# A change to a kernel

A Trainium2 kernel in raw Bass. Each change is traced through the code before it is run; then its result is given, and at the end why.

## The inputs

From the reference program:

~~~python
kernel_name = 'mk_prb_d2_jaxref_r4_50a30c'
~~~

The reference program's inputs, by name, type and shape:

~~~text
L0_attn_x: float32 [1, 4096, 256]
L0_attn_w_qkv: float32 [768, 256]
L0_attn_w_out: float32 [256, 256]
L0_attn_b_out: float32 [256]
L0_attn_proj: float32 [8, 32, 128]
L0_ffn_weight: float32 [256, 256]
L0_ffn_bias: float32 [256]
L1_attn_Wq: float32 [256, 256]
L1_attn_bq: float32 [256]
L1_attn_Wk: float32 [256, 256]
L1_attn_bk: float32 [256]
L1_attn_Wv: float32 [256, 256]
L1_attn_bv: float32 [256]
L1_attn_Wo: float32 [256, 256]
L1_attn_bo: float32 [256]
L1_attn_W1: float32 [256, 1024]
L1_attn_b1: float32 [1024]
L1_attn_W2: float32 [1024, 256]
L1_attn_b2: float32 [256]
L1_attn_g1: float32 [256]
L1_attn_beta1: float32 [256]
L1_attn_g2: float32 [256]
L1_attn_beta2: float32 [256]
L1_ffn_Wfc_s: float32 [256, 1024]
L1_ffn_bfc_s: float32 [1024]
L1_ffn_Wproj_s: float32 [1024, 256]
L1_ffn_bproj_s: float32 [256]
L1_ffn_Wr: float32 [256, 8]
L1_ffn_Wfc: float32 [8, 256, 1024]
L1_ffn_bfc: float32 [8, 1024]
L1_ffn_Wproj: float32 [8, 1024, 256]
L1_ffn_bproj: float32 [8, 256]
~~~

## The kernel

This version passes the check below. Parts that the changes do not touch are left out, as marked.

~~~python
from contextlib import ExitStack
import concourse.bass as bass
from concourse import mybir
f32 = mybir.dt.float32
bf16 = mybir.dt.bfloat16
u32 = mybir.dt.uint32
ALU = mybir.AluOpType
ACT = mybir.ActivationFunctionType
AX = mybir.AxisListType
P = 128
N_TOK = 4096
D = 256
DC = D // P
BLK = 512
NB = N_TOK // BLK
TPB = BLK // P
EPS = 1e-5
H0, HD0, F0 = 8, 32, 128
WIN = 32
QB = 32
FP6_MAX = 7.5
H1, HD1 = 16, 16
HG = 4
NG = H1 // HG
PARTS = 3
# ... lines 26 to 32 stand in the diff
HC = HID // P
NE = 8
def semaphores(nc, ctx, phase, names):
    return {n: ctx.enter_context(nc.semaphore(f"{phase}_{n}")) for n in names.split()}
class Chain:
    def __init__(self, eng, sem):
        self.eng, self.sem, self.base, self.n = eng, sem, 0, 0
    def step(self, ins):
        self.n += 1
        ins.then_inc(self.sem, 1)
        self.eng.wait_ge(self.sem, self.base + self.n)
    def mark(self, ins):
        self.n += 1
        ins.then_inc(self.sem, 1)
def wait_alone(eng, sem, value, spare):
    eng.wait_ge(sem, value)
    eng.sem_inc(spare, 1)
def start_at_one(eng, *sems):
    for s in sems:
        eng.sem_inc(s, 1)
# ... lines 53 to 56 left out
BANKS = 4
FRONT_CHAIN = 58
def front(nc, io, scr):
    with ExitStack() as ctx:
        def sb(name, shape, dt=f32):
            return ctx.enter_context(nc.sbuf_tensor("f_" + name, shape, dt))
        S = semaphores(nc, ctx, "f", "w_load x_load x2_load tab_load consts ident_ok "
                 "chain pchain a_filled a_drained d_filled d_drained "
# ... lines 65 to 87 left out
        X = sb("X", [P, TPB, D])
# ... lines 89 to 99 left out
        QP = sb("QP", [P, H0, 2, BLK])
# ... lines 101 to 110 left out
        parts = sb("parts", [P, PARTS, 4, BLK], bf16)
# ... lines 112 to 127 left out
        D_V, D_WIN, D_ATT, D_OUT, D_GATE, D_QK, D_VA = 0, 2, 10, 14, 16, 18, 26
# ... lines 129 to 131 left out
        def _(sp):
# ... lines 133 to 156 left out
            def rows(t, i):
                return t[bass.ds(i * BLK, BLK), :].rearrange("(t p) c -> p t c", p=P)
            with sp.Fori(0, NB) as i:
                sp.wait_ge(S["xn_ready"], i * TPB + 1)
                sp.dma_start(X[:], rows(io["x"], i)).then_inc(S["x_load"], 16)
# ... lines 162 to 164 left out
                sp.dma_start(tab[:], io["rope"][:, :, bass.ds(i * BLK, BLK)]).then_inc(S["tab_load"], 16)
# ... lines 166 to 169 left out
                sp.dma_start(scr["xn1T"][:, bass.ds(i * BLK, BLK)].rearrange("(c p) n -> p c n", p=P),
                             xn1T[:]).then_inc(S["store_t"], 16)
                sp.wait_ge(S["gates_ready"], i + 1)
                sp.dma_start(scr["gates"][bass.ds(i * BLK, BLK), :].rearrange("(t p) c -> p t c", p=P),
                             gates[:]).then_inc(S["store_g"], 16)
                sp.wait_ge(S["d_drained"], i * D_USES + BANKS + D_USES)
                sp.dma_start(scr["va"][bass.ds(i * BLK, BLK), :].rearrange("(t p) c -> p t c", p=P),
                             va[:].rearrange("p t h e -> p t (h e)")).then_inc(S["store_v"], 16)
                wait_alone(sp, S["lo_ready"], (i + 1) * 4 + 1, S["spare"])
                for n, name in enumerate(("qparts", "kparts")):
                    for r in range(PARTS):
                        sp.dma_start(
                            scr[name][r, :, bass.ds(i * BLK, BLK)].rearrange("(c p) n -> p c n", p=P),
# ... lines 183 to 189 left out
        def _(pool):
            c = Chain(pool, S["pchain"])
            nc.gpsimd.memset(projp[:], 0.0).then_inc(S["consts"], 1)
            c.step(nc.gpsimd.memset(ident[:], 0.0))
            c.step(nc.gpsimd.affine_select(out=ident[:], in_=ident[:], compare_op=ALU.not_equal, fill=1.0,
                                           base=0, pattern=[[-1, P]], channel_multiplier=1))
            c.step(nc.gpsimd.memset(winmask[:], 1.0))
            wv3 = winmask[:].rearrange("p (w e) -> p w e", e=WIN)
            c.step(nc.gpsimd.affine_select(out=wv3, in_=wv3, compare_op=ALU.is_ge, fill=0.0,
                                           base=0, pattern=[[-WIN, P // WIN], [0, WIN]], channel_multiplier=1))
            c.step(nc.gpsimd.affine_select(out=wv3, in_=wv3, compare_op=ALU.is_ge, fill=0.0,
                                           base=WIN - 1, pattern=[[WIN, P // WIN], [0, WIN]], channel_multiplier=-1))
# ... lines 202 to 206 left out
            with pool.Fori(0, NB) as i:
                c.base, c.n = 7 + i * 2, 0
# ... lines 209 to 214 left out
                for m in range(4):
                    pool.wait_ge(S["hi_ready"], i * 4 + m + 1)
                    nc.gpsimd.tensor_tensor(rc[:, m, :], rc[:, m, :], parts[:, 0, m, :], ALU.subtract).then_inc(S["r1_ready"], 1)
                for m in range(4):
                    pool.wait_ge(S["mid_ready"], i * 4 + m + 1)
                    nc.gpsimd.tensor_tensor(parts[:, 2, m, :], rc[:, m, :], parts[:, 1, m, :], ALU.subtract).then_inc(S["lo_ready"], 1)
        @block.scalar
        def _(act):
            act.sem_inc(S["a_drained"], BANKS)
            act.sem_inc(S["feat"], 2)
# ... lines 225 to 227 left out
            with act.Fori(0, NB) as i:
# ... lines 229 to 239 left out
                for u in range(2 * H0):
                    act.wait_ge(S["a_filled"], fil + A_FEAT + u + 1)
                    act.wait_ge(S["feat"], i * 2 * H0 + u + 1)
                    nc.scalar.activation(E[:, u % 2, :], abank(DC + A_FEAT + u), ACT.Exp)
# ... lines 244 to 249 left out
                nc.scalar.activation(gt[1][:], gt[0][:], ACT.Exp).then_inc(S["gate_e_out"], 1)
                for k in range(DC):
                    act.wait_ge(S["a_filled"], fil + A_ZT + k + 1)
                    nc.scalar.activation(zT[:, k, :], abank(DC + A_ZT + k), ACT.Identity,
                                         bias=be1c[:, k:k + 1], scale=g1c[:, k:k + 1]).then_inc(S["a_drained"], 1)
# ... lines 255 to 262 left out
        def _(dve):
            c = Chain(dve, S["chain"])
            V = nc.vector
            dve.sem_inc(S["d_drained"], BANKS)
            def fp6(src, dst, t1, t2, n):
# ... lines 268 to 270 left out
                c.step(V.tensor_reduce(sc[:, 0:g], s3, AX.X, ALU.max, apply_absolute_value=True))
# ... lines 272 to 281 left out
            def norm(src, dst, k, i):
                for t in range(TPB):
                    c.mark(V.bn_stats(st[:, t, :], src[:, t, :]))
                wait_alone(dve, S["chain"], c.base + c.n, S["spare"])
                for t in range(TPB):
                    c.mark(V.bn_aggr(mv[:, t, :], st[:, t, :]))
                dve.wait_ge(S["chain"], c.base + c.n)
# ... lines 289 to 300 left out
            with dve.Fori(0, NB) as i:
                c.base, c.n = pre + i * FRONT_CHAIN, 0
                dfil = i * D_USES
                dve.wait_ge(S["x_load"], 16 * i + 16)
                for ins in norm(X, XN, 0, i):
# ... lines 306 to 318 left out
                for h in range(H0):
                    dve.wait_ge(S["d_filled"], dfil + D_WIN + h + 1)
                    m3 = winmask[:].unsqueeze(1).to_broadcast([P, TPB, P])
                    V.tensor_tensor(SW[:, h, :, :], dbank(D_WIN + h).rearrange("p (t k) -> p t k", t=TPB), m3,
                                    ALU.mult).then_inc(S["d_drained"], 1)
                for k in range(DC):
# ... lines 325 to 327 left out
                    V.tensor_tensor(attT[:, k, :], dbank(D_ATT + 2 * k), rden[:, k, :], ALU.mult).then_inc(S["d_drained"], 2)
# ... lines 329 to 349 left out
                c.step(V.tensor_reduce(g1s[0][:], lg, AX.X, ALU.max))
                V.tensor_tensor(gt[0][:], lg, bcast(g1s[0][:], NE), ALU.subtract).then_inc(S["d_drained"], 2)
                dve.wait_ge(S["gate_e_out"], i + 1)
                c.step(V.tensor_reduce(g1s[0][:], gt[1][:], AX.X, ALU.add))
                c.step(V.reciprocal(g1s[0][:], g1s[0][:]))
                c.step(V.tensor_tensor(gt[1][:], gt[1][:], bcast(g1s[0][:], NE), ALU.mult))
                for k, (src, one) in enumerate(((gt[1], gt[2]), (gt[3], gt[4]))):
                    c.step(V.tensor_reduce(g1s[1][:], src[:], AX.X, ALU.max))
                    c.step(V.tensor_tensor(one[:], src[:], bcast(g1s[1][:], NE), ALU.is_equal))
                    c.step(V.tensor_tensor(one[:], one[:], idxkey[:], ALU.mult))
                    c.step(V.tensor_reduce(g1s[2][:], one[:], AX.X, ALU.max))
                    c.step(V.tensor_tensor(one[:], one[:], bcast(g1s[2][:], NE), ALU.is_equal))
                    if k == 0:
                        c.step(V.scalar_tensor_tensor(gt[3][:], one[:], -2.0, src[:], ALU.mult, ALU.add))
                c.step(V.tensor_tensor(gt[2][:], gt[2][:], gt[4][:], ALU.add))
                c.step(V.tensor_tensor(gt[2][:], gt[2][:], gt[1][:], ALU.mult))
                c.step(V.tensor_reduce(g1s[1][:], gt[2][:], AX.X, ALU.add))
                c.step(V.reciprocal(g1s[1][:], g1s[1][:]))
                dve.wait_ge(S["store_g"], i * 16 + 1)
                V.tensor_tensor(gates[:], gt[2][:], bcast(g1s[1][:], NE), ALU.mult).then_inc(S["gates_ready"], 1)
                dve.wait_ge(S["tab_load"], 16 * i + 16)
                for m in range(4):
                    for s in range(2):
# ... lines 373 to 379 left out
                        V.scalar_tensor_tensor(dst, dbank(u), bqk[:, 2 * m + s:2 * m + s + 1], tab[:, s, :],
                                               ALU.add, ALU.mult).then_inc(S["d_drained"], 1)
# ... lines 382 to 390 left out
        def _(pe):
            T = nc.tensor
            pe.wait_ge(S["ident_ok"], 1)
            pe.wait_ge(S["wq_ready"], 1)
            for k in range(DC):
                pe.wait_ge(S["a_drained"], k + 1)
                for o in range(DC):
                    last = T.transpose(abank(k)[:, o * P:(o + 1) * P], wraw[:, o, k * P:(k + 1) * P], ident[:])
                last.then_inc(S["a_filled"], 1)
            with pe.Fori(0, NB) as i:
                abase, dbase = i * A_USES + DC, i * D_USES
                def transposes(src, use, k):
                    pe.wait_ge(S["a_drained"], abase + use + k + 1)
                    for t in range(TPB):
                        last = T.transpose(abank(DC + use + k)[:, t * P:(t + 1) * P], src[:, t, k * P:(k + 1) * P], ident[:])
                    last.then_inc(S["a_filled"], 1)
# ... lines 407 to 412 left out
                for m in range(2 * DC):
# ... lines 414 to 416 left out
                    for k in range(DC):
                        last = T.matmul(abank(DC + A_QK + m), wqkv[:, k, m * P:(m + 1) * P], xnT[:, k, :],
                                        start=k == 0, stop=k == DC - 1)
                    last.then_inc(S["a_filled"], 1)
                for t in range(TPB):
                    if t % 2 == 0:
                        pe.wait_ge(S["d_drained"], dbase + D_V + t // 2 + 1)
                    for k in range(DC):
                        last = T.matmul(dbank(D_V + t // 2)[:, t % 2 * D:(t % 2 + 1) * D], xnT[:, k, t * P:(t + 1) * P],
                                        wqkv[:, k, 2 * D:3 * D], start=k == 0, stop=k == DC - 1)
                    if t % 2:
                        last.then_inc(S["d_filled"], 1)
                for u in range(2 * H0):
# ... lines 430 to 433 left out
                    T.matmul(abank(DC + A_FEAT + u), projp[:, h, :], qkT[:, DC * s + h // 4, :],
                             start=True, stop=True).then_inc(S["a_filled"], 1)
                for h in range(H0):
                    pe.wait_ge(S["d_drained"], dbase + D_WIN + h + 1)
                    pe.wait_ge(S["feat"], i * 2 * H0 + 2 + 2 * h + 2)
                    for t in range(TPB):
                        last = T.matmul(dbank(D_WIN + h)[:, t * P:(t + 1) * P], QP[:, h, 1, t * P:(t + 1) * P],
                                        QP[:, h, 0, t * P:(t + 1) * P], start=True, stop=True)
                    last.then_inc(S["d_filled"], 1)
                pe.wait_ge(S["d_drained"], dbase + BANKS + D_WIN + H0)
                for k in range(DC):
                    pe.wait_ge(S["d_drained"], dbase + D_ATT + 2 * k + 2)
                    for s in range(2):
                        for t in range(TPB):
                            for j in range(4):
                                h = 4 * k + j
                                lhs = ones32[:] if s else v0[:, t, h * HD0:(h + 1) * HD0]
                                last = T.matmul(dbank(D_ATT + 2 * k + s)[j * HD0:(j + 1) * HD0, t * P:(t + 1) * P],
                                                lhs, SW[:, h, t, :], start=True, stop=True)
                        last.then_inc(S["d_filled"], 1)
                for t in range(TPB):
# ... lines 455 to 458 left out
                    for k in range(DC):
                        T.matmul(dbank(D_OUT + t // 2)[:, t % 2 * D:(t % 2 + 1) * D], attT[:, k, t * P:(t + 1) * P],
                                 wout[:, k, :], start=k == 0, stop=False)
                    for k in range(DC):
                        last = T.matmul(dbank(D_OUT + t // 2)[:, t % 2 * D:(t % 2 + 1) * D], xdT[:, k, t * P:(t + 1) * P],
                                        wdT[:, k, :], start=False, stop=k == DC - 1)
                    if t % 2:
                        last.then_inc(S["d_filled"], 1)
# ... lines 467 to 471 left out
                for t in range(TPB):
                    for k in range(DC):
                        last = T.matmul(dbank(D_GATE)[:, t * NE:(t + 1) * NE], xn1T[:, k, t * P:(t + 1) * P], wr[:, k, :],
                                        start=k == 0, stop=k == DC - 1)
                last.then_inc(S["d_filled"], 2)
# ... lines 477 to 479 left out
                for m in range(4):
                    for s in range(2):
# ... lines 482 to 486 left out
                        for k in range(DC):
                            last = T.matmul(dbank(u), wqk[:, k, w0:w0 + P], zT[:, k, :], start=k == 0, stop=k == DC - 1)
                        last.then_inc(S["d_filled"], 1)
                for t in range(TPB):
                    if t % 2 == 0:
                        pe.wait_ge(S["d_drained"], dbase + D_VA + t // 2 + 1)
                    for k in range(DC):
                        last = T.matmul(dbank(D_VA + t // 2)[:, t % 2 * D:(t % 2 + 1) * D], zT[:, k, t * P:(t + 1) * P],
                                        wv[:, k, :], start=k == 0, stop=k == DC - 1)
                    if t % 2:
                        last.then_inc(S["d_filled"], 1)
def layouts(a):
# ... lines 499 to 501 left out
    col = lambda v: c(v.reshape(-1, P).T)
# ... lines 503 to 509 left out
    return {
        "x": c(a["L0_attn_x"].reshape(N_TOK, D)),
        "wqkvT": c(a["L0_attn_w_qkv"].T), "woutT": c(a["L0_attn_w_out"].T),
# ... lines 513 to 519 left out
        "rope": c(rope), "idxkey": np.tile(np.arange(NE, 0, -1, dtype=np.float32), TPB),
        "Wo": a["L1_attn_Wo"], "bo": a["L1_attn_bo"],
        "W1": a["L1_attn_W1"], "b1c": col(a["L1_attn_b1"]), "W2": a["L1_attn_W2"], "b2": a["L1_attn_b2"],
        "g2c": col(a["L1_attn_g2"]), "be2c": col(a["L1_attn_beta2"]),
        "Wfc_s": a["L1_ffn_Wfc_s"], "bfc_s": col(a["L1_ffn_bfc_s"]),
        "Wproj_s": a["L1_ffn_Wproj_s"], "bproj_s": a["L1_ffn_bproj_s"],
        "Wfc": a["L1_ffn_Wfc"], "bfc": c(a["L1_ffn_bfc"].reshape(NE, HC, P).transpose(2, 0, 1)),
        "Wproj": a["L1_ffn_Wproj"], "bproj": a["L1_ffn_bproj"],
    }
def scratch(nc):
    def dram(name, shape, dt=f32):
        return nc.dram_tensor("scr_" + name, shape, dt).ap()
    return {
        "resid": dram("resid", (N_TOK, D)), "xn1": dram("xn1", (N_TOK, D)), "xn1T": dram("xn1T", (D, N_TOK)),
        "gates": dram("gates", (N_TOK, NE)), "va": dram("va", (N_TOK, H1 * 2 * HD1)),
# ... lines 535 to 543 stand in the diff
            return ctx.enter_context(nc.sbuf_tensor("a_" + name, shape, dt))
# ... lines 545 to 587 stand in the diff
                    rows = slice(HD1 * r, HD1 * (r + 1))
                    heads = slice(G * HG * HD1, (G + 1) * HG * HD1)
                    for b in range(NB):
                        sp.dma_start(QS[j][rows, b * HG * BLK:(b + 1) * HG * BLK].rearrange("e (h n) -> e h n", h=HG),
                                     scr["qparts"][Q_PART[r], heads, b * BLK:(b + 1) * BLK].rearrange(
                                         "(h e) n -> e h n", e=HD1)).then_inc(load[j], 16)
                    sp.dma_start(KS[j][rows, :, :], scr["kparts"][K_PART[r], heads, :].rearrange(
                        "(h e) n -> e h n", e=HD1)).then_inc(load[j], 16)
                w = HG * 2 * HD1
                sp.dma_start(VG[j][:], scr["va"][:, G * w:(G + 1) * w].rearrange(
                    "(k p) c -> p k c", p=P)).then_inc(load[j], 16)
            def store_negmax(n, j, b):
# ... lines 600 to 731 stand in the diff
def tail(nc, io, scr):
    with ExitStack() as ctx:
        acc = ctx.enter_context(nc.sbuf_tensor("t_acc", [P, NB * TPB, D], f32))
        xT = ctx.enter_context(nc.sbuf_tensor("t_xT", [P, DC, N_TOK], f32))
        gates = ctx.enter_context(nc.sbuf_tensor("t_gates", [P, NB * TPB, NE], f32))
        xT_load = ctx.enter_context(nc.semaphore("t_xT_load"))
        feed_forward(nc, io, scr, acc, xT, gates, xT_load)
        experts(nc, io, acc, xT, gates, xT_load)
def feed_forward(nc, io, scr, acc, xT, gates, xT_load):
    with ExitStack() as ctx:
        def sb(name, shape, dt=f32):
            return ctx.enter_context(nc.sbuf_tensor("p_" + name, shape, dt))
        S = semaphores(nc, ctx, "p", "w_load in_load pchain chain ident_ok a_filled a_drained d_filled d_drained "
                 "rstd_in rstd_out z_ready acc_done spare")
        wo = sb("wo", [P, DC, D])
# ... lines 747 to 771 left out
        A_ATT, A_Z, A_H = 0, DC, 2 * DC
# ... lines 773 to 782 left out
        def _(sp):
            start_at_one(sp, S["acc_done"])
            def rows(t, i):
                return t[bass.ds(i * BLK, BLK), :].rearrange("(t p) c -> p t c", p=P)
            for dst, src in weights:
                sp.dma_start(dst, src).then_inc(S["w_load"], 16)
            with sp.Fori(0, NB) as i:
# ... lines 790 to 796 left out
        def _(pool):
            nc.gpsimd.memset(ident[:], 0.0).then_inc(S["pchain"], 1)
            pool.wait_ge(S["pchain"], 1)
            nc.gpsimd.affine_select(out=ident[:], in_=ident[:], compare_op=ALU.not_equal, fill=1.0,
                                    base=0, pattern=[[-1, P]], channel_multiplier=1).then_inc(S["ident_ok"], 1)
            nc.gpsimd.memset(mhalf[:], -0.5).then_inc(S["pchain"], 1)
            pool.wait_ge(S["pchain"], 2)
            with pool.Fori(0, NB) as i:
# ... lines 805 to 807 left out
        def _(act):
            act.sem_inc(S["a_drained"], BANKS)
            act.wait_ge(S["w_load"], 16 * len(weights))
            with act.Fori(0, NB) as i:
# ... lines 812 to 815 left out
                for k in range(DC):
                    act.wait_ge(S["a_filled"], fil + A_Z + k + 1)
                    nc.scalar.activation(zT[:, k, :], abank(A_Z + k), ACT.Identity,
                                         bias=be2c[:, k:k + 1], scale=g2c[:, k:k + 1]).then_inc(S["a_drained"], 1)
# ... lines 820 to 824 left out
        def _(dve):
            V = nc.vector
            c = Chain(dve, S["chain"])
            dve.sem_inc(S["d_drained"], BANKS)
            dve.wait_ge(S["w_load"], 16 * len(weights))
            with dve.Fori(0, NB) as i:
                c.base, c.n = i * FF_CHAIN, 0
# ... lines 832 to 844 left out
                wait_alone(dve, S["chain"], c.base + c.n, S["spare"])
                for t in range(TPB):
                    c.mark(V.bn_aggr(mv[:, t, :], st[:, t, :]))
                dve.wait_ge(S["chain"], c.base + c.n)
                V.tensor_scalar(ve[:], mv[:, :, 1], EPS, None, ALU.add).then_inc(S["rstd_in"], 1)
                dve.wait_ge(S["rstd_out"], i + 1)
                for t in range(TPB):
                    V.tensor_scalar(Y[:, t, :], Y[:, t, :], mv[:, t, 0:1], rstd[:, t:t + 1],
                                    ALU.subtract, ALU.mult).then_inc(S["z_ready"], 1)
                for u in range(2):
                    dve.wait_ge(S["d_filled"], i * FF_D_USES + D_W2 + u + 1)
                    dst = acc[:, bass.ds(i * TPB + 2 * u, 2), :]
# ... lines 857 to 862 left out
        def _(pe):
            T = nc.tensor
            pe.wait_ge(S["ident_ok"], 1)
            pe.wait_ge(S["w_load"], 16 * len(weights))
            with pe.Fori(0, NB) as i:
                abase, dbase = i * FF_A_USES, i * FF_D_USES
                def transposes(src, use, k):
                    pe.wait_ge(S["a_drained"], abase + use + k + 1)
                    for t in range(TPB):
                        last = T.transpose(abank(use + k)[:, t * P:(t + 1) * P], src[:, t, k * P:(k + 1) * P], ident[:])
                    last.then_inc(S["a_filled"], 1)
# ... lines 874 to 877 left out
                for t in range(TPB):
                    if t % 2 == 0:
                        pe.wait_ge(S["d_drained"], dbase + D_WO + t // 2 + 1)
                    for k in range(DC):
                        last = T.matmul(dbank(D_WO + t // 2)[:, t % 2 * D:(t % 2 + 1) * D], attT[:, k, t * P:(t + 1) * P],
                                        wo[:, k, :], start=k == 0, stop=k == DC - 1)
                    if t % 2:
                        last.then_inc(S["d_filled"], 1)
# ... lines 886 to 888 left out
                for m in range(HC):
# ... lines 890 to 892 left out
                    for k in range(DC):
                        last = T.matmul(abank(A_H + m), w1[:, k, m * P:(m + 1) * P], zT[:, k, :],
                                        start=k == 0, stop=k == DC - 1)
                    last.then_inc(S["a_filled"], 1)
                pe.wait_ge(S["a_drained"], abase + BANKS + A_H + HC)
                for t in range(TPB):
                    if t % 2 == 0:
                        pe.wait_ge(S["d_drained"], dbase + D_W2 + t // 2 + 1)
                    for k in range(HC):
                        last = T.matmul(dbank(D_W2 + t // 2)[:, t % 2 * D:(t % 2 + 1) * D], hT[:, k, t * P:(t + 1) * P],
                                        w2[:, k, :], start=k == 0, stop=k == HC - 1)
                    if t % 2:
                        last.then_inc(S["d_filled"], 1)
def experts(nc, io, acc, xT, gates, xT_load):
    with ExitStack() as ctx:
        def sb(name, shape, dt=f32):
            return ctx.enter_context(nc.sbuf_tensor("m_" + name, shape, dt))
        S = semaphores(nc, ctx, "m", "load0 load1 up_done hid_ready down_done down_read acc_done out_store spare")
        load = (S["load0"], S["load1"])
        WF = [sb(f"WF{j}", [P, DC, HID]) for j in range(2)]
        WP = [sb(f"WP{j}", [P, HC, D]) for j in range(2)]
# ... lines 914 to 917 left out
        UP = ctx.enter_context(nc.psum_tensor("m_up", [P, BANKS, BLK], f32))
        DN = ctx.enter_context(nc.psum_tensor("m_dn", [P, BANKS, BLK], f32))
        LOADS = 4
        block = ctx.enter_context(nc.Block())
        @block.sync
        def _(sp):
            start_at_one(sp, S["hid_ready"], S["down_read"], S["acc_done"])
            def fetch(j, wf, wp, bf, bp):
                sp.dma_start(WF[j][:], wf.rearrange("(c p) n -> p c n", p=P)).then_inc(load[j], 16)
                sp.dma_start(WP[j][:], wp.rearrange("(c p) n -> p c n", p=P)).then_inc(load[j], 16)
                sp.dma_start(BF[j][:], bf).then_inc(load[j], 16)
                sp.dma_start(BP[j][:], bp.partition_broadcast(P)).then_inc(load[j], 16)
            def fetch_routed(j, e):
                one = bass.ds(e, 1)
# ... lines 932 to 936 left out
            with sp.Fori(0, NE // 2 - 1) as g:
# ... lines 938 to 945 left out
            with sp.Fori(0, NB) as b:
                sp.wait_ge(S["acc_done"], (NE * NB + b + 1) * TPB + 1)
                sp.dma_start(io["out"][bass.ds(b * BLK, BLK), :].rearrange("(t p) c -> p t c", p=P),
                             acc[:, bass.ds(b * TPB, TPB), :]).then_inc(S["out_store"], 16)
# ... lines 950 to 953 left out
        def _(pe):
            T = nc.tensor
            pe.wait_ge(xT_load, 32)
            def expert(j, e):
                with pe.Fori(0, NB) as b:
                    n = n_of(e, b)
                    def up(m):
# ... lines 961 to 964 left out
                        for k in range(DC):
                            last = T.matmul(UP[:, m % BANKS, :], WF[j][:, k, m * P:(m + 1) * P],
                                            xT[:, k, bass.ds(b * BLK, BLK)], start=k == 0, stop=k == DC - 1)
                        last.then_inc(S["up_done"], 1)
                    def down(m):
                        pe.wait_ge(S["hid_ready"], n * HC + m + 1 + 1)
                        for t in range(TPB):
                            if m == 0:
                                pe.wait_ge(S["down_read"], n * TPB + 1)
                            last = T.matmul(DN[:, t, 0:D], hT[:, m, t * P:(t + 1) * P], WP[j][:, m, :],
                                            start=m == 0, stop=m == HC - 1)
                            if m == HC - 1:
                                last.then_inc(S["down_done"], 1)
# ... lines 978 to 982 left out
            with pe.Fori(0, NE // 2) as g:
                for j in range(2):
                    wait_alone(pe, load[j], (g + 1) * 16 * LOADS, S["spare"])
                    expert(j, 2 * g + j)
            pe.wait_ge(load[0], (NE // 2 + 1) * 16 * LOADS)
            expert(0, NE)
        @block.scalar
        def _(act):
# ... lines 991 to 997 left out
            with act.Fori(0, NE // 2) as g:
                for j in range(2):
                    wait_alone(act, load[j], (g + 1) * 16 * LOADS, S["spare"])
                    expert(j, 2 * g + j)
            act.wait_ge(load[0], (NE // 2 + 1) * 16 * LOADS)
            expert(0, NE)
        @block.vector
        def _(dve):
            V = nc.vector
            dve.wait_ge(xT_load, 32)
            def expert(j, e, routed):
                with dve.Fori(0, NB) as b:
                    n = n_of(e, b)
                    for t in range(TPB):
# ... lines 1012 to 1015 left out
                        if routed:
                            g = gates[:, bass.ds(b * TPB + t, 1), bass.ds(e, 1)].rearrange("p o c -> p (o c)")
                            V.scalar_tensor_tensor(a, tmp[:, t % 2, :], g, a, ALU.mult, ALU.add).then_inc(S["acc_done"], 1)
                        else:
                            V.tensor_tensor(a, tmp[:, t % 2, :], a, ALU.add).then_inc(S["acc_done"], 1)
            with dve.Fori(0, NE // 2) as g:
                for j in range(2):
                    wait_alone(dve, load[j], (g + 1) * 16 * LOADS, S["spare"])
                    expert(j, 2 * g + j, True)
            dve.wait_ge(load[0], (NE // 2 + 1) * 16 * LOADS)
# ... lines 1026 to 1043 left out
~~~

## The check

Each version is built for the chip and then run in the instruction-level simulator with its race detector on. The run must end, and the outputs must be finite and agree with the reference within bounds. A version can fail by a data race, a semaphore race, a deadlock, NaN or inf, wrong values, a read of memory that it has not written, or a refusal by the build. The simulator fills memory that was never written with NaN and refuses most reads of bytes that still belong to an earlier tile. The race detector takes semaphore waits and drains, with what follows from them, as order. Queue order serves between TensorE's matmuls and transposes, except in the row-tile case below; on another engine it does not order a compute instruction's write after an earlier compute instruction's read, whatever the distance. It also counts as data races, when nothing orders them, two engines on one PSUM bank and 32-partition quadrant, reads included; two matmuls from different row tiles of one tiling mode into one bank and quadrant; and two Pool instructions in which different Q7 cores both read or both write the same 16 partitions, the cores being counted from each operand's start partition. A wait on an engine's compute instruction covers its earlier compute instructions. Most reads of SBUF or PSUM bytes last written under another tensor's name are refused, padding included.

## Change 1, to the kernel above

~~~diff
--- before.py
+++ after.py
@@ -26,7 +26,6 @@
 Q_PART = (0, 0, 1, 1, 0, 2)
 K_PART = (0, 1, 0, 1, 2, 0)
 ROWS = HD1 * len(Q_PART)
-STACK = ROWS + PARTS
 KT = N_TOK // P
 KB = N_TOK // BLK
 HID = 1024
@@ -535,9 +534,25 @@
         "qparts": dram("qparts", (PARTS, D, N_TOK), bf16), "kparts": dram("kparts", (PARTS, D, N_TOK), bf16),
         "att": dram("att", (N_TOK, D)),
     }
-NM = HG * TPB * KB
-MAX_UNITS = 28
+SHIFTS = 2
+STACK = ROWS + SHIFTS
+CHUNKS = HG * KT
+PERIODS = (CHUNKS + 2) // 3
+GROUPS = 2 * PERIODS - 1
+PAIRS = HG * TPB * KB // 2
+LEAD = 12
+TURN_OUT = 2
+TURN_MAX = 39
+EVENTS = PAIRS + 2
+HEAD_EVENTS = PAIRS + 1 + LEAD
+RING = 12
 SOFT_SCALE = float(HD1) ** -0.5
+def pairs_by(p):
+    return PAIRS * p // PERIODS
+def group_of(chunk):
+    return chunk // 3 * 2 + (chunk % 3 == 2)
+def weigh_at(u):
+    return (HG * u + HG - 1) // 3 + 1
 def attention(nc, io, scr):
     with ExitStack() as ctx:
         def sb(name, shape, dt=f32):
@@ -545,43 +560,46 @@
         def pb(name, shape, dt=f32):
             return ctx.enter_context(nc.psum_tensor("a_" + name, shape, dt))
         S = semaphores(nc, ctx, "a", "load0 load1 ones_ok ident_ok pchain chain qk_done exp_done av_done o_copied "
-                 "chunk_done chunk_max negmax_ready negmaxT_done negmaxT_copied negmax_load outT_done "
+                 "mp_full mp_free negmax_ready negmaxT_copied negmax_load "
                  "normed att_store spare")
         load = (S["load0"], S["load1"])
         LOADS = (NB + 1) * len(Q_PART) + 1
         KS = [sb(f"KS{j}", [STACK, HG, N_TOK], bf16) for j in range(2)]
         QS = [sb(f"QS{j}", [STACK, NB * HG * BLK], bf16) for j in range(2)]
         VG = [sb(f"VG{j}", [P, KT, HG * 2 * HD1]) for j in range(2)]
-        PT = sb("PT", [P, 2, HG, BLK])
-        MX = sb("MX", [P, NM])
+        PT = sb("PT", [P, RING, BLK])
+        MX = sb("MX", [P, PAIRS])
         neg = sb("neg", [P, HG * TPB])
-        negparts = sb("negparts", [P, PARTS, HG * TPB], bf16)
-        negT = sb("negT", [PARTS * HG * TPB, P], bf16)
+        negparts = sb("negparts", [P, SHIFTS, HG * TPB], bf16)
+        negT = sb("negT", [SHIFTS * HG * TPB, P], bf16)
         OS = sb("OS", [P, BLK])
         rd = sb("rd", [P, TPB, HG])
         AO = sb("AO", [P, TPB, HG * HD1])
         identf = sb("identf", [P, P])
         identb = sb("identb", [P, P], bf16)
-        ST = pb("ST", [P, HG, BLK])
-        MP = pb("MP", [P, 2, BLK])
+        STA = pb("STA", [P, 2, BLK])
+        STB = pb("STB", [P, BLK])
+        MP = pb("MP", [P, 2, 2, BLK])
         OT = pb("OT", [P, BLK])
-        TR = pb("TR", [P, BLK])
-        negT_ps = TR[:].bitcast(bf16)[0:PARTS * HG * TPB, 0:P]
+        def negT_ps(slot):
+            return MP[:, slot, 0, :].bitcast(bf16)[0:SHIFTS * HG * TPB, 0:P]
         block = ctx.enter_context(nc.Block())
         @block.gpsimd
         def _(pool):
             for j in range(2):
                 nc.gpsimd.memset(KS[j][ROWS:STACK, :, :], 1.0).then_inc(S["ones_ok"], 1)
                 pool.wait_ge(S["ones_ok"], j + 1)
+            nc.gpsimd.memset(OS[:], 1.0).then_inc(S["pchain"], 1)
             nc.gpsimd.memset(identf[:], 0.0).then_inc(S["pchain"], 1)
-            pool.wait_ge(S["pchain"], 1)
+            pool.wait_ge(S["pchain"], 2)
             nc.gpsimd.affine_select(out=identf[:], in_=identf[:], compare_op=ALU.not_equal, fill=1.0,
                                     base=0, pattern=[[-1, P]], channel_multiplier=1).then_inc(S["pchain"], 1)
-            pool.wait_ge(S["pchain"], 2)
+            pool.wait_ge(S["pchain"], 3)
             nc.gpsimd.tensor_copy(identb[:], identf[:]).then_inc(S["ident_ok"], 1)
         @block.sync
         def _(sp):
-            start_at_one(sp, S["o_copied"], S["normed"], S["av_done"], S["outT_done"], S["att_store"])
+            start_at_one(sp, S["normed"])
+            sp.sem_inc(S["att_store"], 17)
             def load_group(G):
                 j = G % 2
                 for r in range(len(Q_PART)):
@@ -600,132 +618,223 @@
                 sp.wait_ge(S["negmaxT_copied"], n + 1)
                 sp.dma_start(QS[j][ROWS:STACK, bass.ds(b * HG * BLK, HG * BLK)], negT[:]).then_inc(S["negmax_load"], 16)
             def store_out(n, G, b):
-                sp.wait_ge(S["normed"], n + 1 + 1)
+                sp.wait_ge(S["normed"], n + 2 + 1)
                 sp.dma_start(scr["att"][bass.ds(b * BLK, BLK), G * HG * HD1:(G + 1) * HG * HD1].rearrange(
                     "(t p) c -> p t c", p=P), AO[:]).then_inc(S["att_store"], 16)
             load_group(0)
             load_group(1)
             store_negmax(0, 0, 0)
             for G in range(NG):
+                n = G * NB
+                if G:
+                    store_out(n - 1, G - 1, NB - 1)
                 if 1 <= G < NG - 1:
-                    sp.wait_ge(S["av_done"], G * NB * KT + 1)
+                    sp.wait_ge(S["av_done"], (n + 1) * KT)
                     load_group(G + 1)
-                with sp.Fori(0, NB - 1) as b:
-                    store_negmax(G * NB + b + 1, G % 2, b + 1)
-                    store_out(G * NB + b, G, b)
+                store_negmax(n + 1, G % 2, 1)
+                with sp.Fori(1, NB - 1) as b:
+                    store_out(n + b - 1, G, b - 1)
+                    store_negmax(n + b + 1, G % 2, b + 1)
+                store_out(n + NB - 2, G, NB - 2)
                 if G < NG - 1:
-                    store_negmax((G + 1) * NB, 1 - G % 2, 0)
-                store_out(G * NB + NB - 1, G, NB - 1)
-            sp.wait_ge(S["att_store"], NG * NB * 16 + 1)
+                    store_negmax(n + NB, 1 - G % 2, 0)
+            store_out(NG * NB - 1, NG - 1, NB - 1)
+            sp.wait_ge(S["att_store"], NG * NB * 16 + 17)
         @block.tensor
         def _(pe):
             T = nc.tensor
-            def max_chunk(n, j, b, m):
-                h, t, kb = m // (TPB * KB), m // KB % TPB, m % KB
-                pe.wait_ge(S["chunk_max"], n * NM + max(m - 1, 0))
-                T.matmul(MP[:, m % 2, :], QS[j][0:ROWS, bass.ds((b * HG + h) * BLK + t * P, P)],
-                         KS[j][0:ROWS, h, kb * BLK:(kb + 1) * BLK], start=True, stop=True).then_inc(S["chunk_done"], 1)
-            def negmax_transpose(n):
+            def room(e):
+                pe.wait_ge(S["mp_free"], e + 1)
+            def max_pair(e, slot, j, b, x):
+                h, t, kb = x // (TPB * KB // 2), x // (KB // 2) % TPB, x % (KB // 2) * 2
+                room(e)
+                for i in range(2):
+                    last = T.matmul(MP[:, slot, i, :], QS[j][0:ROWS, bass.ds((b * HG + h) * BLK + t * P, P)],
+                                    KS[j][0:ROWS, h, (kb + i) * BLK:(kb + i + 1) * BLK], start=True, stop=True)
+                last.then_inc(S["mp_full"], 1)
+            def negmax_transpose(e, slot, n):
+                room(e)
                 wait_alone(pe, S["negmax_ready"], n + 1, S["spare"])
-                T.transpose(negT_ps, negparts[:].rearrange("p r c -> p (r c)"), identb[:]).then_inc(S["negmaxT_done"], 1)
+                T.transpose(negT_ps(slot), negparts[:].rearrange("p r c -> p (r c)"), identb[:]).then_inc(S["mp_full"], 1)
+            def out_transpose(e, slot, n):
+                room(e)
+                pe.wait_ge(S["o_copied"], n + 1)
+                for t in range(TPB):
+                    last = T.transpose(MP[:, slot, 0, t * P:(t + 1) * P], OS[:, t * P:(t + 1) * P], identf[:])
+                last.then_inc(S["mp_full"], 1)
+            def score(n, j, b, p, wide):
+                for i in range(2 if wide else 1):
+                    c = 3 * p + (i if wide else 2)
+                    u, h = c // HG, c % HG
+                    last = T.matmul(STA[:, i, :] if wide else STB[:], KS[j][:, h, u * P:(u + 1) * P],
+                                    QS[j][:, bass.ds((b * HG + h) * BLK, BLK)], start=True, stop=True)
+                last.then_inc(S["qk_done"], 1)
+            def score_first(n, j, b):
+                pe.wait_ge(S["negmax_load"], 16 * (n + 1))
+                pe.wait_ge(S["exp_done"], n * GROUPS + 2)
+                score(n, j, b, 0, True)
+                score(n, j, b, 0, False)
             def weigh(n, j, u):
-                pe.wait_ge(S["exp_done"], 2 * (n * KT + u + 1))
+                pe.wait_ge(S["exp_done"], n * GROUPS + 2 + group_of(HG * u + HG - 1) + 1)
                 if u == 0:
                     pe.wait_ge(S["o_copied"], n + 1)
                 for h in range(HG):
                     w = slice(h * 2 * HD1, (h + 1) * 2 * HD1)
-                    last = T.matmul(OT[w, :], VG[j][:, u, w], PT[:, u % 2, h, :], start=u == 0, stop=u == KT - 1)
+                    last = T.matmul(OT[w, :], VG[j][:, u, w], PT[:, (HG * u + h) % RING, :], start=u == 0, stop=u == KT - 1)
                 last.then_inc(S["av_done"], 1)
-            def one_block(G, b, ahead):
-                n, j, m = G * NB + b, G % 2, 0
-                pe.wait_ge(S["negmax_load"], 16 * (n + 1))
-                for u in range(KT):
-                    until = min(NM, (u + 1) * NM // MAX_UNITS)
-                    for half in range(2):
-                        if u:
-                            pe.wait_ge(S["exp_done"], 2 * (n * KT + u) - 1 + half)
-                        for h in (2 * half, 2 * half + 1):
-                            last = T.matmul(ST[:, h, :], KS[j][:, h, u * P:(u + 1) * P],
-                                            QS[j][:, bass.ds((b * HG + h) * BLK, BLK)], start=True, stop=True)
-                        last.then_inc(S["qk_done"], 1)
-                        if ahead:
-                            stop = until if half else (m + until) // 2
-                            while m < stop:
-                                max_chunk(n + 1, *ahead, m)
-                                m += 1
-                    if u:
-                        weigh(n, j, u - 1)
-                    if ahead and u == KT - 2:
-                        negmax_transpose(n + 1)
+            def one_block(G, b, next1, next2):
+                n, j, k = G * NB + b, G % 2, 0
+                done = {weigh_at(u): u for u in range(KT - 1)}
+                for p in range(PERIODS):
+                    if p:
+                        pe.wait_ge(S["exp_done"], n * GROUPS + 2 + 2 * (p - 1) + 1)
+                        score(n, j, b, p, True)
+                    for x in range(pairs_by(p), pairs_by(p + 1)):
+                        if x == pairs_by(p) + 1 and p in done:
+                            weigh(n, j, done[p])
+                        e = HEAD_EVENTS + n * EVENTS + k
+                        if x < PAIRS - LEAD and next1:
+                            max_pair(e, (HEAD_EVENTS + k) % 2, *next1, x + LEAD)
+                        if x >= PAIRS - LEAD and next2:
+                            max_pair(e, (HEAD_EVENTS + k) % 2, *next2, x - PAIRS + LEAD)
+                        k += 1
+                    if p in done and pairs_by(p + 1) < pairs_by(p) + 2:
+                        weigh(n, j, done[p])
+                    if p == TURN_OUT:
+                        out_transpose(HEAD_EVENTS + n * EVENTS + k, (HEAD_EVENTS + k) % 2, n)
+                        k += 1
+                    if p == TURN_MAX:
+                        if next1:
+                            negmax_transpose(HEAD_EVENTS + n * EVENTS + k, (HEAD_EVENTS + k) % 2, n + 1)
+                        k += 1
+                    if p and p < PERIODS - 1:
+                        pe.wait_ge(S["exp_done"], n * GROUPS + 2 + 2 * (p - 1) + 2)
+                        score(n, j, b, p, False)
+                if next1:
+                    score_first(n + 1, *next1)
                 weigh(n, j, KT - 1)
-                pe.wait_ge(S["o_copied"], n + 1 + 1)
-                pe.wait_ge(S["normed"], n + 1)
-                if ahead:
-                    pe.wait_ge(S["negmaxT_copied"], n + 2)
-                for t in range(TPB):
-                    last = T.transpose(TR[:, t * P:(t + 1) * P], OS[:, t * P:(t + 1) * P], identf[:])
-                last.then_inc(S["outT_done"], 1)
             pe.wait_ge(S["ident_ok"], 1)
             pe.wait_ge(S["ones_ok"], 2)
             pe.wait_ge(load[0], LOADS * 16)
-            for m in range(NM):
-                max_chunk(0, 0, 0, m)
-            negmax_transpose(0)
+            for x in range(PAIRS):
+                max_pair(x, x % 2, 0, 0, x)
+            negmax_transpose(PAIRS, PAIRS % 2, 0)
+            for x in range(LEAD):
+                max_pair(PAIRS + 1 + x, (PAIRS + 1 + x) % 2, 0, 1, x)
+            score_first(0, 0, 0)
             for G in range(NG):
-                with pe.Fori(0, NB - 1) as b:
-                    one_block(G, b, (G % 2, b + 1))
-                if G < NG - 1:
-                    pe.wait_ge(load[1 - G % 2], LOADS * 16 * ((G + 1) // 2 + 1))
-                    one_block(G, NB - 1, (1 - G % 2, 0))
-                else:
-                    one_block(G, NB - 1, None)
+                j, last = G % 2, G == NG - 1
+                with pe.Fori(0, NB - 2) as b:
+                    one_block(G, b, (j, b + 1), (j, b + 2))
+                if not last:
+                    pe.wait_ge(load[1 - j], LOADS * 16 * ((G + 1) // 2 + 1))
+                one_block(G, NB - 2, (j, NB - 1), None if last else (1 - j, 0))
+                one_block(G, NB - 1, None if last else (1 - j, 0), None if last else (1 - j, 1))
+            e = HEAD_EVENTS + NG * NB * EVENTS
+            out_transpose(e, e % 2, NG * NB)
         @block.scalar
         def _(act):
-            with act.Fori(0, NG * NB) as n:
-                for u in range(KT):
-                    for half in range(2):
-                        act.wait_ge(S["qk_done"], 2 * (n * KT + u) + half + 1)
-                        if half == 0:
-                            act.wait_ge(S["av_done"], n * KT + max(u - 1, 0) + 1)
-                        nc.scalar.activation(PT[:, u % 2, 2 * half:2 * half + 2, :], ST[:, 2 * half:2 * half + 2, :],
-                                             ACT.Exp, scale=SOFT_SCALE).then_inc(S["exp_done"], 1)
-                act.wait_ge(S["av_done"], (n + 1) * KT + 1)
-                act.wait_ge(S["outT_done"], n + 1)
+            act.sem_inc(S["exp_done"], 2)
+            act.sem_inc(S["av_done"], KT)
+            act.sem_inc(S["o_copied"], 1)
+            def exps(n, p, wide):
+                g = 2 * p + (not wide)
+                c = 3 * p + (0 if wide else 2)
+                last = c + (1 if wide else 0)
+                act.wait_ge(S["qk_done"], n * GROUPS + g + 1)
+                if last >= RING:
+                    act.wait_ge(S["av_done"], (n + 1) * KT + (last - RING) // HG + 1)
+                else:
+                    before = max((x + CHUNKS - CHUNKS % RING if x < CHUNKS % RING else x + CHUNKS - CHUNKS % RING - RING) // HG
+                                 for x in range(c, last + 1))
+                    act.wait_ge(S["av_done"], n * KT + before + 1)
+                if wide:
+                    nc.scalar.activation(PT[:, c % RING:c % RING + 2, :], STA[:], ACT.Exp,
+                                         scale=SOFT_SCALE).then_inc(S["exp_done"], 1)
+                else:
+                    nc.scalar.activation(PT[:, c % RING, :], STB[:], ACT.Exp, scale=SOFT_SCALE).then_inc(S["exp_done"], 1)
+            def one_block(n, more):
+                for p in range(1, PERIODS):
+                    exps(n, p, True)
+                    if p < PERIODS - 1:
+                        exps(n, p, False)
+                if more:
+                    exps(n + 1, 0, True)
+                    exps(n + 1, 0, False)
+                act.wait_ge(S["av_done"], (n + 2) * KT)
+                act.wait_ge(S["mp_full"], HEAD_EVENTS + n * EVENTS + pairs_by(TURN_OUT + 1) + 1)
                 nc.scalar.copy(OS[:], OT[:]).then_inc(S["o_copied"], 1)
+            exps(0, 0, True)
+            exps(0, 0, False)
+            with act.Fori(0, NG * NB - 1) as n:
+                one_block(n, True)
+            one_block(NG * NB - 1, False)
         @block.vector
         def _(dve):
             V = nc.vector
             c = Chain(dve, S["chain"])
-            FIRST, STEPS = 6, 7
-            def maxima(n, base):
-                c.base, c.n = base, 0
-                for m in range(NM):
-                    dve.wait_ge(S["chunk_done"], n * NM + m + 1)
-                    V.reduce_max(MX[:, m:m + 1], MP[:, m % 2, :], AX.X).then_inc(S["chunk_max"], 1)
-                dve.wait_ge(S["chunk_max"], (n + 1) * NM)
-                c.step(V.reduce_max(neg[:], MX[:].rearrange("p (c k) -> p c k", k=KB), AX.X))
-                c.step(V.tensor_scalar(neg[:], neg[:], -1.0, None, ALU.mult))
-                for r in range(PARTS - 1):
-                    c.step(V.tensor_copy(negparts[:, r, :], neg[:]))
-                    c.step(V.tensor_tensor(neg[:], neg[:], negparts[:, r, :], ALU.subtract))
-                V.tensor_copy(negparts[:, PARTS - 1, :], neg[:]).then_inc(S["negmax_ready"], 1)
-                dve.wait_ge(S["negmaxT_done"], n + 1)
-                V.tensor_copy(negT[:], negT_ps).then_inc(S["negmaxT_copied"], 1)
-            def normalise(n):
-                dve.wait_ge(S["outT_done"], n + 1 + 1)
-                o4 = TR[:].rearrange("p (t h e) -> p t h e", t=TPB, h=HG)
+            FIRST, STEPS = 3, 4
+            dve.sem_inc(S["mp_free"], 2)
+            def maximum(e, slot, x):
+                dve.wait_ge(S["mp_full"], e + 1)
+                V.reduce_max(MX[:, x:x + 1], MP[:, slot, :, :].rearrange("p a n -> p (a n)"), AX.X).then_inc(S["mp_free"], 1)
+            def shifts(n, e):
+                dve.wait_ge(S["mp_free"], e + 2)
+                dve.wait_ge(S["negmaxT_copied"], n + 1)
+                c.step(V.tensor_reduce(neg[:], MX[:].rearrange("p (c k) -> p c k", k=KB // 2), AX.X, ALU.max, negate=True))
+                c.step(V.tensor_copy(negparts[:, 0, :], neg[:]))
+                c.step(V.tensor_tensor(neg[:], neg[:], negparts[:, 0, :], ALU.subtract))
+                V.tensor_copy(negparts[:, 1, :], neg[:]).then_inc(S["negmax_ready"], 1)
+            def spread(n, e, slot):
+                dve.wait_ge(S["mp_full"], e + 1)
+                dve.wait_ge(S["negmax_load"], n * 16 + 1)
+                V.tensor_copy(negT[:], negT_ps(slot)).then_inc(S["negmaxT_copied"], 1)
+                dve.wait_ge(S["negmaxT_copied"], n + 1 + 1)
+                dve.sem_inc(S["mp_free"], 1)
+            def normalise(n, e, slot):
+                dve.wait_ge(S["mp_full"], e + 1)
+                o4 = MP[:, slot, 0, :].rearrange("p (t h e) -> p t h e", t=TPB, h=HG)
                 c.step(V.reciprocal(rd[:], o4[:, :, :, HD1]))
                 dve.wait_ge(S["att_store"], n * 16 + 1)
                 V.tensor_tensor(AO[:].rearrange("p t (h e) -> p t h e", h=HG), o4[:, :, :, 0:HD1],
                                 bcast(rd[:], HD1), ALU.mult).then_inc(S["normed"], 1)
-            maxima(0, 0)
+                dve.wait_ge(S["normed"], n + 1 + 1)
+                dve.sem_inc(S["mp_free"], 1)
+            def one_block(n, more1, more2):
+                c.base, c.n, k = FIRST + n * STEPS, 0, 0
+                for p in range(PERIODS):
+                    for x in range(pairs_by(p), pairs_by(p + 1)):
+                        e = HEAD_EVENTS + n * EVENTS + k
+                        if x < PAIRS - LEAD and more1:
+                            maximum(e, (HEAD_EVENTS + k) % 2, x + LEAD)
+                        if x == PAIRS - LEAD - 1 and more1:
+                            shifts(n + 1, e)
+                        if x >= PAIRS - LEAD and more2:
+                            maximum(e, (HEAD_EVENTS + k) % 2, x - PAIRS + LEAD)
+                        k += 1
+                    if p == TURN_OUT:
+                        normalise(n, HEAD_EVENTS + n * EVENTS + k, (HEAD_EVENTS + k) % 2)
+                        k += 1
+                    if p == TURN_MAX:
+                        if more1:
+                            spread(n + 1, HEAD_EVENTS + n * EVENTS + k, (HEAD_EVENTS + k) % 2)
+                        k += 1
+            for x in range(PAIRS):
+                maximum(x, x % 2, x)
+            shifts(0, PAIRS - 1)
+            spread(0, PAIRS, PAIRS % 2)
+            for x in range(LEAD):
+                maximum(PAIRS + 1 + x, (PAIRS + 1 + x) % 2, x)
             assert c.n == FIRST
-            with dve.Fori(0, NG * NB - 1) as n:
-                maxima(n + 1, FIRST + n * STEPS)
-                normalise(n)
+            with dve.Fori(0, NG * NB - 2) as n:
+                one_block(n, True, True)
                 assert c.n == STEPS
-            c.base, c.n = FIRST + (NG * NB - 1) * STEPS, 0
-            normalise(NG * NB - 1)
+            n = NG * NB - 2
+            one_block(n, True, False)
+            one_block(n + 1, False, False)
+            e = HEAD_EVENTS + (n + 2) * EVENTS
+            c.base, c.n = FIRST + (n + 2) * STEPS, 0
+            normalise(n + 2, e, e % 2)
 FF_A_USES = 12
 FF_D_USES = 4
 FF_CHAIN = 12
~~~

### Trace

1. Hunks in order.
 - Constants: `STACK = ROWS + PARTS` goes; `SHIFTS`, `CHUNKS`, `PERIODS`, `GROUPS`, `PAIRS`, `LEAD`, `EVENTS`, `HEAD_EVENTS`, `RING` and three helpers come in.
 - Allocation: `PT` becomes a ring of 12, `MX` has 64 columns, `negparts` and `negT` carry two parts. PSUM becomes `STA`, `STB`, `MP`, `OT`. Semaphores `chunk_done`, `chunk_max`, `negmaxT_done`, `outT_done` go; `mp_full` and `mp_free` come in.
 - Pool: memset of `OS`, and the `pchain` counts shift.
 - SP: start values, and the order of `store_out` and `store_negmax`.
 - PE: pairs of max matmuls, transposes into `MP`, `score`, `weigh`, block order.
 - ACT: start values and exps in groups of two banks and one.
 - DVE: `maximum`, `shifts`, `spread`, `normalise` and their order.

2. Constants by hand. `CHUNKS` = 4*32 = 128, `PERIODS` = 130//3 = 43, `GROUPS` = 85, `PAIRS` = 64, `EVENTS` = 66, `HEAD_EVENTS` = 77. Period 42 has wide chunks 126 and 127, group 84, and no narrow one, so 85 groups agree. `weigh_at` gives 2, 3, 4, 6, ... and 42 for u=30, all distinct; u=31 comes after the loop. Head events are 0..63, 64 and 65..76, which makes 77.

3. Space. PSUM holds 2+1+4+1 = 8 banks of 2 KiB, which is exactly full. SBUF per partition is KS 64 KiB, QS 64, VG 32, PT 24, OS 2, AO 1 and about 1.5 of small tensors, near 189 KiB. The Trainium skill's SBUF page leaves about 208 KiB usable. It fits.

4. Do the two shift rows line up? `negT` is [32, 128] and the DMA destination `QS[j][ROWS:STACK, ...]` is [2, 2048]: 4096 elements each. Row r*16+h*4+t spreads to column h*512+t*128, and `score` reads the same layout. A coarser shift is the same for every key of a query, so it cancels in the division. No fault there.

5. Pool. `OS` and `identf` memsets each add 1 to `pchain`, followed by a wait for 2; the affine_select makes 3, and the copy follows a wait for 3. Each KS memset is also waited for. The Q7 rule on differing start partitions is met by those waits.

6. MP slots in the head. `dve.sem_inc(S["mp_free"], 2)`; `room(e)` waits for e+1. Event 0 needs 1 and event 1 needs 2, both there. Event 2 needs 3, which means the reduce of event 0 has ended. Event 63 needs 64, hence the reduces of 0..61. DVE waits for `mp_full` e+1 before it reads. A slot is two whole banks, so the PE write and the DVE read never share a bank. The pair handshake holds.

7. First call of `shifts`: `shifts(0, PAIRS - 1)`, so e=63. `dve.wait_ge(S["mp_free"], e + 2)` is a wait for 65. After all 64 reduces the value is 66; 65 is reached with event 62. Does it cover the write of `MX[:, 63:64]`? It does not; the last reduce may be unfinished when the tensor_reduce reads `MX`. The Vector page of the Trainium skill says that a same-engine read after write is not made safe by the DRAIN. This is a possible race, if the read is reached with nothing else between.

8. The next line of `shifts` is `dve.wait_ge(S["negmaxT_copied"], n + 1)`, with n=0 a wait for 1. Who raises `negmaxT_copied`? The only increment is in `spread`: `V.tensor_copy(negT[:], negT_ps(slot)).then_inc(S["negmaxT_copied"], 1)`. Is there a start value? SP has `start_at_one(sp, S["normed"])` and `sp.sem_inc(S["att_store"], 17)`. ACT starts `exp_done`, `av_done` and `o_copied`. DVE starts `mp_free`. PE and Pool start none. The hunks and the context between them cover the attention function's synchronisation code, so no left-out line there can supply it. The value is 0.

9. The first `spread` is `spread(0, PAIRS, PAIRS % 2)`, which stands after `shifts(0, ...)` in the same DVE stream. DVE therefore waits for an increment that its own later instruction makes, and the tensor_reduce of step 7 is never reached.

10. The others at that moment. PE ends pair 63, `room(64)` passes at 65, then `wait_alone(pe, S["negmax_ready"], 1, ...)`: `negmax_ready` is raised only at the end of `shifts`. SP has issued `load_group(0)` and `load_group(1)` and stands in `store_negmax(0, 0, 0)` at `negmaxT_copied` >= 1. ACT stands in `exps(0, 0, True)` at `qk_done` >= 1, which needs `score_first` on PE. Nobody can move.

11. Even past that, `spread(0)` has `dve.wait_ge(S["negmax_load"], n * 16 + 1)`, a wait for 1 before the copy that the SP DMA needs; `negmax_load` also starts at 0 and only that DMA raises it. Then `negmaxT_copied` >= 2 would follow a single increment. These are two further blocks of the same kind, each independent of timing.

12. Can something be reported earlier? ACT's first `av_done` wait is for 31 against a start of 32, by ACT itself. PE's additions to `av_done` come only after exps, so after ACT's increment. `reduce_max` over 1024 elements of two banks is one PSUM input with an SBUF output, legal on DVE. The bitcast view is bf16 [32, 128], matching the transpose of bf16 `negparts`. The head up to pair 63 shows no unordered access.

13. Weighing: the short `mp_free` wait is a possible race that stands behind a wait that cannot be met. The wait on `negmaxT_copied` for 1 in `shifts(0, ...)` is certain on every schedule and is met first. The forecast is that all of DVE, PE, SP and ACT stop in the head of attention.

Verdict before the run: it deadlocks (chance of passing: 3 in 100).

### Result

The version deadlocked.

~~~text
DeadlockException: Deadlock detected!
simulate(): machine quiescent with 9 timeline(s) still parked — deadlock:
  Core 0: DVE waits for an instruction of its own.
  The program has branches, so an instruction said to be still to come may never run.
  Core 0: DVE is stuck at I-11458 (TensorReduce, kernel.py:784): a_negmaxT_copied (Sem147) is 0 and must be >= 1. DVE I-11467 (TensorCopy, kernel.py:791) would add 1, but comes 5 instructions after this wait, on the same engine; 2 more instructions would add to it.
  Core 0: PL is stuck at I-11961 (EventSemaphore, just before kernel.py:907): barrier_Pool_Activation_PE_DVE_SP_gather (Sem96) is 0 and must be >= 4. SP I-11958 (Drain, just after kernel.py:622) would add 1, but comes 163 instructions after I-1443, where SP is stuck; 11 more instructions would add to it.
  Core 0: SP is stuck at I-1443 (DMACopy, kernel.py:619): a_negmaxT_copied (Sem147) is 0 and must be >= 1. DVE I-11467 (TensorCopy, kernel.py:791) would add 1, but comes 5 instructions after I-11458, where DVE is stuck; 2 more instructions would add to it.
  Core 0: PE is stuck at I-1924 (EventSemaphore, just before kernel.py:658): a_negmax_ready (Sem146) is 0 and must be >= 1. DVE I-11464 (TensorCopy, kernel.py:787) would add 1, but comes 3 instructions after I-11458, where DVE is st
~~~

## Trying a fix

Steps 8 and 9 found it: DVE's TensorReduce wants `a_negmaxT_copied` >= 1 at 0, and I-11467, five instructions later, raises it. Exact counts in `shifts` and `spread` cure this and step 11; SP and PE already count from zero. Step 7's wait becomes `e + 3`.

~~~diff
--- before.py
+++ after.py
@@ -698,9 +698,9 @@
                         if x >= PAIRS - LEAD and next2:
                             max_pair(e, (HEAD_EVENTS + k) % 2, *next2, x - PAIRS + LEAD)
-                        k += 1
+                        k += bool(next1 if x < PAIRS - LEAD else next2)
                     if p in done and pairs_by(p + 1) < pairs_by(p) + 2:
                         weigh(n, j, done[p])
                     if p == TURN_OUT:
-                        out_transpose(HEAD_EVENTS + n * EVENTS + k, (HEAD_EVENTS + k) % 2, n)
+                        out_transpose(HEAD_EVENTS + n * EVENTS + k - (0 if next1 else LEAD), (HEAD_EVENTS + k) % 2, n)
                         k += 1
                     if p == TURN_MAX:
@@ -731,5 +731,5 @@
                 one_block(G, NB - 2, (j, NB - 1), None if last else (1 - j, 0))
                 one_block(G, NB - 1, None if last else (1 - j, 0), None if last else (1 - j, 1))
-            e = HEAD_EVENTS + NG * NB * EVENTS
+            e = HEAD_EVENTS + (NG * NB - 1) * EVENTS - LEAD + 1
             out_transpose(e, e % 2, NG * NB)
         @block.scalar
@@ -763,5 +763,5 @@
                     exps(n + 1, 0, False)
                 act.wait_ge(S["av_done"], (n + 2) * KT)
-                act.wait_ge(S["mp_full"], HEAD_EVENTS + n * EVENTS + pairs_by(TURN_OUT + 1) + 1)
+                act.wait_ge(S["mp_full"], HEAD_EVENTS + n * EVENTS + (pairs_by(TURN_OUT + 1) if more else -LEAD) + 1)
                 nc.scalar.copy(OS[:], OT[:]).then_inc(S["o_copied"], 1)
             exps(0, 0, True)
@@ -780,6 +780,6 @@
                 V.reduce_max(MX[:, x:x + 1], MP[:, slot, :, :].rearrange("p a n -> p (a n)"), AX.X).then_inc(S["mp_free"], 1)
             def shifts(n, e):
-                dve.wait_ge(S["mp_free"], e + 2)
-                dve.wait_ge(S["negmaxT_copied"], n + 1)
+                dve.wait_ge(S["mp_free"], e + 3)
+                dve.wait_ge(S["negmaxT_copied"], n)
                 c.step(V.tensor_reduce(neg[:], MX[:].rearrange("p (c k) -> p c k", k=KB // 2), AX.X, ALU.max, negate=True))
                 c.step(V.tensor_copy(negparts[:, 0, :], neg[:]))
@@ -788,7 +788,7 @@
             def spread(n, e, slot):
                 dve.wait_ge(S["mp_full"], e + 1)
-                dve.wait_ge(S["negmax_load"], n * 16 + 1)
+                dve.wait_ge(S["negmax_load"], n * 16)
                 V.tensor_copy(negT[:], negT_ps(slot)).then_inc(S["negmaxT_copied"], 1)
-                dve.wait_ge(S["negmaxT_copied"], n + 1 + 1)
+                dve.wait_ge(S["negmaxT_copied"], n + 1)
                 dve.sem_inc(S["mp_free"], 1)
             def normalise(n, e, slot):
@@ -812,7 +812,7 @@
                         if x >= PAIRS - LEAD and more2:
                             maximum(e, (HEAD_EVENTS + k) % 2, x - PAIRS + LEAD)
-                        k += 1
+                        k += bool(more1 if x < PAIRS - LEAD else more2)
                     if p == TURN_OUT:
-                        normalise(n, HEAD_EVENTS + n * EVENTS + k, (HEAD_EVENTS + k) % 2)
+                        normalise(n, HEAD_EVENTS + n * EVENTS + k - (0 if more1 else LEAD), (HEAD_EVENTS + k) % 2)
                         k += 1
                     if p == TURN_MAX:
@@ -833,6 +833,5 @@
             one_block(n, True, False)
             one_block(n + 1, False, False)
-            e = HEAD_EVENTS + (n + 2) * EVENTS
-            c.base, c.n = FIRST + (n + 2) * STEPS, 0
+            e = HEAD_EVENTS + (n + 1) * EVENTS - LEAD + 1
             normalise(n + 2, e, e % 2)
 FF_A_USES = 12
~~~

The first waits become 0, which the passing kernel's first `chunk_max` wait also was. A hidden fault is mended too: block 30 skips 12 pairs and block 31 makes only the output event, yet both were numbered as full. The event numbers that PE, ACT and DVE wait for now count only events made. The last `normalise` continues the chain at 128, not 131. Slot parity holds, since `LEAD` and `EVENTS` are even. The remaining risk is an unseen race in this long pipeline. Chance of passing: 77 in 100.

The patched version passed the check.

The run confirms that the patched version ends, without a reported race and with agreeing values; it was not run on a chip. The patch cures the deadlock and gives up no part of the change: the ring of 12, the paired matmuls and both lookaheads remain. No run tested `e + 3`, the event counts of blocks 30 and 31, or the dropped `c.base` line alone, so each rests on recounting.

## Why change 1 failed

A wait cannot be met by an increment placed behind it on the same engine; that follows from program order in the code. Before the change, DVE had no wait on `negmaxT_copied`; right before copying `negT`, `maxima` waited for PE's `negmaxT_done`. A chip would hang too; the Trainium skill's page on debugging hangs names unsatisfiable semaphore waits as a cause of hangs.

The trace in hindsight. The forecast was right: the message confirms the DVE, PE and SP positions of steps 9 and 10. The deciding steps that hold are 8 and 9. Step 11's two further blocks follow from the code but were never reached; the patched version has neither.

The trace missed a later block. In block 30 `k += 1` counted seven absent pairs before `negmax_transpose`. With H = `HEAD_EVENTS + 30 * EVENTS`, its `room(e)` asked `mp_free` for H + 61, while only H + 55 could be reached. The last `normalise` also set a `chain` base of 131, though block 31 makes one step, not four, and the count there is 128. The event numbers and chain counts that the patched version waits for count only events and steps that occur.

Step 7's race is another fault behind the deadlock: `e + 2` is 65, met after event 62, so the write of the last `MX` column is uncovered. The patched version waits for `e + 3`, 66. No run showed that race or the late blocks, so they stand on the code.

To carry over. When a change adds or re-bases a wait on a semaphore, evaluate it for the first trip with the actual start value, and for the last trips with the increments that are actually made. Check that the increment it needs does not stand behind it, either on the same engine or, as with `negmax_load` in step 11, through another engine that waits for a later instruction of this one.
